# Four-layer cross-attention with gating and normalization over groups of sequences

A Trainium2 kernel in raw Bass, and a series of changes to it. Each change is traced through the code, then its result is given.

The kernel processes 16 groups of 8 sequences, with a software pipeline in which one loop trip runs the chain of group j + 1 and the finish (last attention layer and output) of group j. Every engine but the sync engine walks the same list of steps from `order`, and each step does only that engine's share. Eight PSUM banks are dealt out in rotation to three classes of tiles; `bank_filled` counts the fills of a bank, `O` tiles excepted, and `emptied` makes the tensor engine wait for the signal of the previous tile's reader. The tensor engine does matmuls and transposes, the scalar and vector engines evacuate PSUM, and GpSimd normalizes probabilities and computes reciprocal roots. The sync engine loads inputs and stores results, with semaphores guarding the staging buffers.

## The inputs

The reference program's inputs, by name, type and shape:

~~~text
x: float32 [128, 64, 128]
ctx_1024: float32 [128, 64, 128]
L0_xattn_Wq: float32 [128, 128]
L0_xattn_bq: float32 [128]
L0_xattn_Wk: float32 [128, 128]
L0_xattn_bk: float32 [128]
L0_xattn_Wv: float32 [128, 128]
L0_xattn_bv: float32 [128]
L0_xattn_Wo: float32 [128, 128]
L0_xattn_bo: float32 [128]
L0_xattn_ln1_g: float32 [128]
L0_xattn_ln1_b: float32 [128]
L0_xattn_W1: float32 [128, 512]
L0_xattn_b1: float32 [512]
L0_xattn_W2: float32 [512, 128]
L0_xattn_b2: float32 [128]
L0_xattn_ln2_g: float32 [128]
L0_xattn_ln2_b: float32 [128]
L1_xattn_Wq: float32 [128, 128]
L1_xattn_bq: float32 [128]
L1_xattn_Wk: float32 [128, 128]
L1_xattn_bk: float32 [128]
L1_xattn_Wv: float32 [128, 128]
L1_xattn_bv: float32 [128]
L1_xattn_Wo: float32 [128, 128]
L1_xattn_bo: float32 [128]
L1_xattn_W1: float32 [128, 512]
L1_xattn_b1: float32 [512]
L1_xattn_W2: float32 [512, 128]
L1_xattn_b2: float32 [128]
L2_xattn_Wt: float32 [128, 128]
L2_xattn_bt: float32 [128]
L2_xattn_Wv: float32 [128, 128]
L2_xattn_bv: float32 [128]
L2_xattn_Wg: float32 [128, 256]
L2_xattn_bg: float32 [128]
L2_xattn_gamma: float32 [128]
L2_xattn_beta: float32 [128]
L3_xattn_wq: float32 [128, 1024]
L3_xattn_wk: float32 [128, 1024]
L3_xattn_wv: float32 [128, 1024]
L3_xattn_wo: float32 [1024, 128]
L3_xattn_norm_w: float32 [128]
~~~

## The kernel

This version passes the check below. Parts that the changes do not touch are left out, as marked.

~~~python
from contextlib import ExitStack
import concourse.bass as bass
from concourse import mybir
F32 = mybir.dt.float32
BF16 = mybir.dt.bfloat16
ALU = mybir.AluOpType
ACT = mybir.ActivationFunctionType
AX = mybir.AxisListType
P = 128
B, L = 128, 64
GB = 8
TOK = GB * L
CH = TOK // P
G = B // GB
FT = 4
PAIRS = 8
LN_EPS = 1e-5
RMS_EPS = 1e-6
SCALE8 = 8.0 ** -0.5
NBANK = 8
NSLOT = 4
NSLOT_T = 2
DEPTH = 4
VEC = {n: i for i, n in enumerate(
# ... lines 25 to 27 left out
SQ = ["Wq0", "Wk0", "Wv0", "Wo0", "Wq1", "Wk1", "Wv1", "Wo1", "WtT", "WvisT", "WgtT", "WgvT"]
WCOL = {n: i * P for i, n in enumerate(SQ)}
# ... lines 30 to 34 left out
WCOLS = _at
CCOL = {"ident": 0, "causal": 128, "m_sa": 192, "m_c": 196, "m_a": 200, "m_v": 202}
CCOLS = 202 + 128
def order(phase):
    chain = [("load",)]
    for l in range(2):
        chain += [("qk", l), ("v", l)] + [("att", l, s) for s in range(GB + DEPTH)] + [("attout", l)]
        if l == 0:
            chain += [("lnT", 0), ("lnZ", 0), ("lnF", 0)]
        chain += [("ffn", l)]
        if l == 0:
            chain += [("lnT", 1), ("lnZ", 1), ("lnF", 1)]
    chain += [("vis",), ("tp",), ("agree",), ("gate", 0), ("gate", 1), ("gate", 2),
              ("lnT", 2), ("lnZ", 2), ("lnY",), ("lnF", 2)]
    last = GB + DEPTH - 1
    finish = [("q3", p) for p in range(PAIRS)] + [("att3", s) for s in range(GB + DEPTH)] \
        + [("out3", k) for k in range(CH)]
    finish_after = {("load",): 2, ("qk", 0): 2, ("v", 0): 2, ("att", 0, 0): 2, ("att", 0, last): 1,
                    ("attout", 0): 1, ("lnT", 0): 1, ("lnZ", 0): 1, ("lnF", 0): 1, ("ffn", 0): 1,
                    ("lnT", 1): 1, ("lnZ", 1): 1, ("lnF", 1): 1, ("qk", 1): 1, ("v", 1): 1,
                    ("att", 1, last): 1, ("attout", 1): 2, ("ffn", 1): 2}
    kv = [("k3", p) for p in range(PAIRS)] + [("v3", b) for b in range(GB)]
    kv_after = {("vis",): 1, ("tp",): 1, ("agree",): 2, ("gate", 0): 2, ("gate", 1): 2, ("gate", 2): 1,
                ("lnT", 2): 2, ("lnZ", 2): 3, ("lnY",): 2}
    if phase == "last":
        return finish
    weave(chain, kv, kv_after)
    if phase == "body":
        weave(chain, finish, finish_after)
    return chain
def weave(steps, fillers, after):
    assert sum(after.values()) == len(fillers)
    fillers = list(fillers)
    for step, n in after.items():
        i = steps.index(step) + 1
        steps[i:i] = fillers[:n]
        del fillers[:n]
def tiles_of(step):
# ... lines 73 to 79 left out
    if kind == "att":
        _, l, s = step
        return ([("S", l, s)] if s < GB else []) + ([("PT", l, s - 3)] if 0 <= s - 3 < GB else []) \
            + ([("O", l, (s - DEPTH) // 4)] if s >= DEPTH and (s - DEPTH) % 4 == 0 else [])
    if kind == "attout":
        return [("o", step[1])]
    if kind in ("lnT", "lnF"):
        return [step]
    if kind == "ffn":
        return [("h", step[1], j) for j in range(FT)] + [("f", step[1])]
    if kind == "vis":
        return ["vis", "gv"]
    if kind == "tp":
        return ["tp"]
    if kind == "agree":
        return ["gp", "ag"]
    if kind in ("gate", "lnZ", "lnY"):
        return []
    if kind == "out3":
        return ["y3"] if step[1] == 0 else []
    if kind in ("k3", "v3", "q3"):
        return [step]
    if kind == "att3":
        s = step[1]
        return ([("PT3", s - 3)] if 0 <= s - 3 < GB else []) + ([("O3", s - DEPTH)] if s >= DEPTH else []) \
            + ([("S3", s)] if s < GB else [])
    raise KeyError(kind)
def read_by(tile):
    kind, rest = (tile, ()) if isinstance(tile, str) else (tile[0], tile[1:])
    if kind in ("S", "PT"):
        return {"S": "exp_ready", "PT": "probT_ready"}[kind], GB * rest[0] + rest[1] + 1
    if kind in ("q", "k"):
        return {"q": "qm_ready", "k": "km_ready"}[kind], rest[0] + 1
    if kind in ("v", "O"):
        return {"v": "vm_ready", "O": "ctx_half"}[kind], 2 * rest[0] + rest[1] + 1
    if kind in ("o", "f"):
        return "f_ready", 2 * rest[0] + (1 if kind == "o" else 2)
    if kind == "h":
        return "h_ready", FT * rest[0] + rest[1] + 1
    if kind == "lnT":
        return "z_ready", rest[0] + 1
    if kind == "lnF":
        return ("ln_out", rest[0] + 1) if rest[0] < 2 else ("ynT_ready", 1)
    if kind in ("k3", "v3", "q3", "S3", "PT3", "O3"):
        name = {"S3": "exp3_ready", "PT3": "prob3T_ready", "O3": "ctx3_ready"}.get(kind, kind + "_ready")
        return name, rest[0] + 1
    return {"xT": "xT_ready", "cT": "cT_ready", "vis": "vis_ready", "gv": "gv_ready", "tp": "tp_ready",
            "gp": "gate_b", "ag": "centred", "y3": "out_ready"}[kind], 1
FINISH_TILES = ("q3", "S3", "PT3", "O3", "y3")
BANKS = {"chain": (0, 1, 2, 3), "fill": (4, 5, 6), "values": (7,)}
def banks_for(tile):
    if tile[0] == "O":
        return "values"
    return "fill" if tile[0] in ("k3", "v3") or is_finish(tile) else "chain"
def is_finish(tile):
    return (tile if isinstance(tile, str) else tile[0]) in FINISH_TILES
class Signal:
    def __init__(self, sem, per_group):
        self.sem, self.per_group = sem, per_group
    def __call__(self, group, n):
        return self.sem, group * self.per_group + n
class Turn:
    ON_BANK, BANK = {}, {}
    TILES = {ph: [t for s in order(ph) for t in tiles_of(s)] for ph in ("first", "body", "last")}
    def __init__(self, phase, j=0):
        self.phase, self.j = phase, j
        self.chain = {"first": 0, "body": j + 1, "last": None}[phase]
        self.finish = {"first": None, "body": j, "last": G - 1}[phase]
        self.before = {"first": lambda b: 0,
                       "body": lambda b: self.uses("first", b) + j * self.uses("body", b),
                       "last": lambda b: self.uses("first", b) + (G - 1) * self.uses("body", b)}[phase]
    def bank_in(self, phase, tile):
        banks = BANKS[banks_for(tile)]
        tiles = [t for t in self.TILES[phase] if banks_for(t) == banks_for(tile)]
        return banks[(tiles.index(tile) - len(tiles)) % len(banks)]
    def on_bank(self, phase, b):
        if (phase, b) not in self.ON_BANK:
            self.ON_BANK[phase, b] = [t for t in self.TILES[phase] if self.bank_in(phase, t) == b]
        return self.ON_BANK[phase, b]
    def fillings(self, phase, b):
        return [t for t in self.on_bank(phase, b) if t[0] != "O"]
    def uses(self, phase, b):
        return len(self.fillings(phase, b))
    def bank(self, tile):
        if (self.phase, tile) not in self.BANK:
            self.BANK[self.phase, tile] = self.bank_in(self.phase, tile)
        return self.BANK[self.phase, tile]
    def filled(self, tile):
        b = self.bank(tile)
        return self.before(b) + self.fillings(self.phase, b).index(tile) + 1
    def previous(self, tile):
        b = self.bank(tile)
        tiles = self.on_bank(self.phase, b)
        i = tiles.index(tile)
        if i:
            old = tiles[i - 1]
            return old, self.finish if is_finish(old) else self.chain
        if self.phase == "first":
            return None, None
        old = self.on_bank("body", b)[-1]
        assert not is_finish(old) and old == self.on_bank("first", b)[-1]
        return old, self.finish
def xattn_sequence_kernel(nc, x, ctx_in, weights, vectors, gamma_rows, beta_rows, constants, out):
    with ExitStack() as stack:
        def sb(name, shape, dt=F32):
            return stack.enter_context(nc.sbuf_tensor(name, shape, dt))
        def sem(name):
            return stack.enter_context(nc.semaphore(name))
# ... lines 188 to 201 left out
        def w(name, c0=0, n=P):
            return wt[:, WCOL[name] + c0:WCOL[name] + c0 + n]
        def v(name):
            return vec[:, VEC[name]:VEC[name] + 1]
        def c(name, k=0, n=1):
            return cst[:, CCOL[name] + k:CCOL[name] + k + n]
# ... lines 208 to 243 left out
        Q3 = sb("Q3", [P, PAIRS, GB, L])
        K3 = sb("K3", [P, PAIRS, GB, 2, L])
        V3 = sb("V3", [P, GB, PAIRS, 2, L])
        psum = [stack.enter_context(nc.psum_tensor(f"bank{i}", [P, 512], F32)) for i in range(NBANK)]
        bank_filled = [sem(f"bank_filled{i}") for i in range(NBANK)]
        signals = {}
        def signal(name, per_group):
            signals[name] = Signal(sem(name), per_group)
            return signals[name]
        x_loaded = signal("x_loaded", 32)
        y_out_free = signal("y_out_free", 16)
        out_ready = signal("out_ready", 1)
        xT_ready = signal("xT_ready", 1)
        cT_ready = signal("cT_ready", 1)
        qm_ready = signal("qm_ready", 2)
        km_ready = signal("km_ready", 2)
        vm_ready = signal("vm_ready", 4)
# ... lines 261 to 318 left out
        def emptied(turn, tile):
            old, group = turn.previous(tile)
            if old is None:
                return None
            name, n = read_by(old)
            return signals[name](group, n)
        def filled(turn, tile):
            return bank_filled[turn.bank(tile)], turn.filled(tile)
        def run(eng, steps):
            for s in order("first"):
                steps(Turn("first"), s)
            with eng.Fori(0, G - 1) as j:
                turn = Turn("body", j)
                for s in order("body"):
                    steps(turn, s)
            for s in order("last"):
                steps(Turn("last"), s)
        block = stack.enter_context(nc.Block())
        @block.sync
        def _(sp):
            sp.dma_start(wt[:, :], weights).then_inc(setup_loaded, 16)
            for dst, src in ((vec, vectors), (cst, constants), (gamma, gamma_rows)):
                sp.dma_start(dst[:, :], src).then_inc(setup_loaded, 16)
            sp.dma_start(beta[:, :], beta_rows).then_inc(y_out_free.sem, 16)
            def load(group):
                rows = x[bass.ds(group * TOK, TOK), :].rearrange("(c p) f -> p c f", p=P)
                sp.dma_start(x_in[:, :, :], rows).then_inc(x_loaded.sem, 16)
                rows = ctx_in[bass.ds(group * TOK, TOK), :].rearrange("(c p) f -> p c f", p=P)
                sp.dma_start(c_in[:, :, :], rows).then_inc(x_loaded.sem, 16)
            def store(group):
                sp.wait_ge(*out_ready(group, 1))
                rows = out[bass.ds(group * TOK, TOK), :].rearrange("(c p) f -> p c f", p=P)
                sp.dma_start(rows, y_out[:, :, :]).then_inc(y_out_free.sem, 16)
            load(0)
            sp.wait_ge(*xT_ready(0, 1))
            sp.wait_ge(*cT_ready(0, 1))
            load(1)
            with sp.Fori(0, G - 2) as j:
                store(j)
                sp.wait_ge(*xT_ready(j + 1, 1))
                sp.wait_ge(*cT_ready(j + 1, 1))
                load(j + 2)
            store(G - 2)
            store(G - 1)
            sp.wait_ge(y_out_free.sem, 16 * (G + 1))
        @block.tensor
        def _(pe):
            pe.wait_ge(setup_loaded, 16 * 4)
            pe.wait_ge(setup_done, 2)
            def fill(turn, tile, last):
                last.then_inc(bank_filled[turn.bank(tile)], 1)
            def mm(o, lhsT, rhs, start=True, stop=True):
                return nc.tensor.matmul(o, lhsT, rhs, start=start, stop=stop, skip_group_check=True)
            def linear(turn, tile, wname, src, c0=0):
                if emptied(turn, tile):
                    pe.wait_ge(*emptied(turn, tile))
                o = psum[turn.bank(tile)]
                fill(turn, tile, mm(o[:, :], w(wname, c0), src))
            def transpose4(turn, tile, src):
                if emptied(turn, tile):
                    pe.wait_ge(*emptied(turn, tile))
                o = psum[turn.bank(tile)]
                for k in range(CH):
                    last = nc.tensor.transpose(o[:, k * P:(k + 1) * P], src(k), ident)
                fill(turn, tile, last)
            def attention(turn, g, s, sm, n0, S_, PT_, scores, values):
                if s < GB and sm is not softmax3:
                    scores(s)
                if 0 <= s - 1 < GB:
                    b = s - 1
                    o = psum[turn.bank((*S_, b))]
                    pe.wait_ge(*sm.max_ready(g, n0 + b + 1))
                    mm(o[:, :], ident_b[:, :], sm.negmax[:, b % NSLOT, :].unsqueeze(2).broadcast_to([P, 8, L]),
                       start=False).then_inc(sm.shifted.sem, 1)
                if 0 <= s - 3 < GB:
                    b = s - 3
                    pe.wait_ge(*sm.norm_ready(g, n0 + b + 1))
                    pr = sm.prob[:, b % NSLOT].rearrange("p c k -> p (c k)")
                    transpose4(turn, (*PT_, b), lambda k: pr[:, k * P:(k + 1) * P])
                if s >= DEPTH:
                    b = s - DEPTH
                    pe.wait_ge(*sm.probT_ready(g, n0 + b + 1))
                    values(b)
                if s < GB and sm is softmax3:
                    scores(s)
            def steps(turn, step):
                kind, g = step[0], turn.chain
                if kind == "load":
                    pe.wait_ge(*x_loaded(g, 32))
                    transpose4(turn, "xT", lambda k: x_in[:, k, :])
                    transpose4(turn, "cT", lambda k: c_in[:, k, :])
                elif kind == "qk":
                    l = step[1]
                    if l == 0:
# ... lines 413 to 430 left out
                elif kind == "att":
                    l, s = step[1], step[2]
                    def scores(b):
                        if b == 0:
                            pe.wait_ge(*qm_ready(g, l + 1))
                            pe.wait_ge(*km_ready(g, l + 1))
                        tile = ("S", l, b)
                        if emptied(turn, tile):
                            pe.wait_ge(*emptied(turn, tile))
                        o = psum[turn.bank(tile)]
                        if l == 0:
                            mm(o[:, :], ident_b[:, :], causal_b[:, :].unsqueeze(1).broadcast_to([P, 8, L]),
                               stop=False)
                        for k in range(2):
                            last = mm(o[:, 256 * k:256 * (k + 1)],
                                      Qm[:, b, 2 * k:2 * k + 2, :].rearrange("p a q -> p (a q)"),
                                      Km[:, b, :, :].rearrange("p c k -> p (c k)"),
                                      start=(l == 1 and k == 0))
                        fill(turn, tile, last)
                    def values(b):
                        tile = ("O", l, b // 4)
                        if b == 0:
                            pe.wait_ge(*vm_ready(g, 2 * l + 2))
                        if b % 4 == 0 and emptied(turn, tile):
                            pe.wait_ge(*emptied(turn, tile))
                        o = psum[turn.bank(tile)]
                        for t in range(4):
                            last = mm(o[32 * t:32 * t + 32, (b % 4) * P:(b % 4 + 1) * P],
                                      Vm[:, b, 32 * t:32 * t + 32], softmax01.probT[:, b % NSLOT_T, t, :])
                        last.then_inc(pv_done.sem, 1)
# ... lines 461 to 471 left out
                elif kind == "lnF":
                    if step[1] < 2:
                        pe.wait_ge(*z_ready(g, step[1] + 1))
                    else:
                        pe.wait_ge(*yn_ready(g, 1))
                    transpose4(turn, step, lambda k: z[:, k, :])
                elif kind == "ffn":
# ... lines 479 to 492 left out
                elif kind == "vis":
                    pe.wait_ge(*pooled_ready(g, 1))
                    if emptied(turn, "vis"):
                        pe.wait_ge(*emptied(turn, "vis"))
                    o = psum[turn.bank("vis")]
                    fill(turn, "vis", mm(o[:, 0:GB], w("WvisT"), pooled[:, :]))
                    pe.wait_ge(*vis_ready(g, 1))
                    if emptied(turn, "gv"):
                        pe.wait_ge(*emptied(turn, "gv"))
                    o = psum[turn.bank("gv")]
                    fill(turn, "gv", mm(o[:, 0:GB], w("WgvT"), vis[:, :]))
                elif kind == "tp":
                    pe.wait_ge(*f_ready(g, 4))
                    linear(turn, "tp", "WtT", x1T[:, :])
                elif kind == "agree":
                    pe.wait_ge(*tp_ready(g, 1))
                    linear(turn, "gp", "WgtT", tpT[:, :])
# ... lines 510 to 525 left out
                elif kind == "q3":
                    pe.wait_ge(*ynT_ready(turn.finish, 1))
                    linear(turn, step, "wq3", ynT[:, :], step[1] * P)
                elif kind == "att3":
                    g3, s = turn.finish, step[1]
                    def scores3(b):
                        if b == 0:
                            pe.wait_ge(*q3_ready(g3, PAIRS))
                            pe.wait_ge(*k3_ready(g3, PAIRS))
                            pe.wait_ge(*v3_ready(g3, GB))
                        tile = ("S3", b)
# ... lines 537 to 558 left out
                elif kind == "out3":
                    k = step[1]
                    if k == 0:
                        pe.wait_ge(*ctx3_ready(turn.finish, GB))
                        pe.wait_ge(*emptied(turn, "y3"))
                    o = psum[turn.bank("y3")]
                    for p in range(PAIRS):
                        last = mm(o[:, k * P:(k + 1) * P],
                                  Q3[:, p, 2 * k:2 * k + 2, :].rearrange("p b q -> p (b q)"),
                                  w("wo3", p * P), start=(p == 0), stop=(p == PAIRS - 1))
                    if k == CH - 1:
                        fill(turn, "y3", last)
            run(pe, steps)
        @block.scalar
        def _(act):
            act.wait_ge(setup_loaded, 16 * 4)
            act.wait_ge(setup_done, 2)
            def steps(turn, step):
                kind, g = step[0], turn.chain
                if kind == "load":
                    act.wait_ge(*filled(turn, "xT"))
                    o = psum[turn.bank("xT")]
                    nc.scalar.activation(xT[:, :], o[:, :], ACT.Identity).then_inc(xT_ready.sem, 1)
                elif kind == "qk":
                    l = step[1]
                    tile = ("q", l)
                    act.wait_ge(*filled(turn, tile))
                    o = psum[turn.bank(tile)]
                    for k in range(4):
# ... lines 588 to 590 left out
                elif kind in ("att", "att3"):
# ... lines 592 to 594 left out
                    S_, PT_ = (("S3",), ("PT3",)) if three else (("S", step[1]), ("PT", step[1]))
                    if 0 <= s - 1 < GB:
                        b = s - 1
                        act.wait_ge(*sm.shifted(grp, n0 + b + 1))
                        o = psum[turn.bank((*S_, b))]
                        nc.scalar.activation(sm.prob[:, b % NSLOT].rearrange("p c k -> p (c k)"), o[:, :], ACT.Exp,
                                             scale=sm.scale).then_inc(sm.exp_ready.sem, 1)
                    if 0 <= s - 3 < GB:
                        b = s - 3
                        tile = (*PT_, b)
                        act.wait_ge(*filled(turn, tile))
                        if not three and n0 + b >= NSLOT_T:
                            act.wait_ge(*pv_done(grp, n0 + b + 1 - NSLOT_T))
                        o = psum[turn.bank(tile)]
                        nc.scalar.activation(sm.probT[:, b % NSLOT_T].rearrange("p t q -> p (t q)"), o[:, :],
                                             ACT.Identity).then_inc(sm.probT_ready.sem, 1)
                    if three and s >= DEPTH:
                        b = s - DEPTH
                        tile = ("O3", b)
                        act.wait_ge(*filled(turn, tile))
                        o = psum[turn.bank(tile)]
                        nc.scalar.activation(
# ... lines 617 to 619 left out
                elif kind == "lnF":
                    n = step[1]
                    act.wait_ge(*filled(turn, step))
                    o = psum[turn.bank(step)]
                    if n < 2:
# ... lines 625 to 630 left out
                elif kind == "lnZ" and step[1] == 2:
                    act.wait_ge(*y_ready(g, 1))
                    for k in range(CH):
                        last = nc.scalar.activation(sq[:, k, :], y[:, k, :], ACT.Square, scale=P ** -0.5,
                                                    accum_out=msum[:, k:k + 1])
                    last.then_inc(square_done.sem, 1)
                elif kind == "ffn":
                    l = step[1]
                    for j in range(FT):
                        tile = ("h", l, j)
                        act.wait_ge(*filled(turn, tile))
                        o = psum[turn.bank(tile)]
                        nc.scalar.activation(hT[:, j, :], o[:, :], ACT.Relu if l == 0 else ACT.Gelu_apprx_tanh,
                                             bias=v(f"b1_{l}_{j}")).then_inc(h_ready.sem, 1)
                elif kind == "tp":
                    act.wait_ge(*filled(turn, "tp"))
                    o = psum[turn.bank("tp")]
                    nc.scalar.activation(tpT[:, :], o[:, :], ACT.Identity, bias=v("bt")).then_inc(tp_ready.sem, 1)
                elif kind == "gate" and step[1] == 0:
                    act.wait_ge(*centred(g, 1))
                    nc.scalar.activation(route[:, :], agree_in[:, :], ACT.Exp, scale=2.0)\
                        .then_inc(agree_exp.sem, 1)
                elif kind == "gate" and step[1] == 1:
                    act.wait_ge(*gate_b(g, 1))
                    nc.scalar.activation(gate[:, :], tpT[:, :], ACT.Tanh, bias=bg_half[:, 0:1], scale=0.5)\
                        .then_inc(gate_ready.sem, 1)
                elif kind == "q3":
                    p = step[1]
                    act.wait_ge(*filled(turn, step))
                    o = psum[turn.bank(step)]
                    last = nc.scalar.activation(Q3[:, p].rearrange("p b q -> p (b q)"), o[:, :], ACT.Identity)
                    last.then_inc(q3_ready.sem, 1)
                elif kind == "v3":
                    b = step[1]
                    act.wait_ge(*filled(turn, step))
                    o = psum[turn.bank(step)]
                    for c2 in range(2):
                        h = slice(64 * c2, 64 * c2 + 64)
                        last = nc.scalar.activation(V3[h, b, :, c2, :], o[h, :].rearrange("k (p d) -> k p d", p=PAIRS),
                                                    ACT.Identity)
                    last.then_inc(v3_ready.sem, 1)
            run(act, steps)
        @block.gpsimd
        def _(pool):
            pool.memset(V3[:, :, :, :, :], 0.0)
            pool.memset(half[:, :], -0.5)
            pool.memset(ln_eps[:, :], LN_EPS)
            pool.memset(rms_eps[:, :], RMS_EPS)
            pool.memset(ones[:, :], 1.0).then_inc(setup_done, 1)
            pool.wait_ge(setup_done, 2)
            def steps(turn, step):
                kind, g = step[0], turn.chain
                if kind in ("att", "att3"):
                    three = kind == "att3"
                    s = step[-1]
                    sm, grp, n0 = (softmax3, turn.finish, 0) if three else (softmax01, g, GB * step[1])
                    if 0 <= s - 2 < GB:
                        b = s - 2
                        pool.wait_ge(*sm.rinv_ready(grp, n0 + b + 1))
                        pr = sm.prob[:, b % NSLOT]
                        ri = sm.rinv[:, b % NSLOT, :].unsqueeze(2).broadcast_to([P, 8, L])
                        nc.gpsimd.tensor_tensor(pr, pr, ri, ALU.mult).then_inc(sm.norm_ready.sem, 1)
                elif kind == "lnT":
                    n = step[1]
                    pool.wait_ge(*mv_ready(g, n + 1))
                    nc.gpsimd.tensor_tensor(var_eps[:, :], mv[:, :, 1], ln_eps[:, :], ALU.add)\
                        .then_inc(var_ready.sem, 1)
                    pool.wait_ge(*var_ready(g, n + 1))
                    nc.gpsimd.tensor_tensor(rstd[:, :], var_eps[:, :], half[:, :], ALU.pow)\
                        .then_inc(rstd_ready.sem, 1)
                elif kind == "lnY":
                    pool.wait_ge(*square_done(g, 1))
                    nc.gpsimd.tensor_tensor(ms_eps[:, :], msum[:, :], rms_eps[:, :], ALU.add)\
                        .then_inc(ms_ready.sem, 1)
                    pool.wait_ge(*ms_ready(g, 1))
                    nc.gpsimd.tensor_tensor(rms[:, :], ms_eps[:, :], half[:, :], ALU.pow)\
                        .then_inc(rms_ready.sem, 1)
            run(pool, steps)
        @block.vector
        def _(dve):
            dve.memset(K3[:, :, :, :, :], 0.0)
            dve.wait_ge(setup_loaded, 16 * 4)
            dve.tensor_copy(ident_b[:, :], ident)
            dve.tensor_copy(causal_b[:, :], c("causal", 0, L))
            for l in range(2):
                dve.tensor_scalar(bqm[:, l, :], c("m_sa", 0, 4), v(f"bq{l}"), None, ALU.mult)
            dve.tensor_scalar(bg_half[:, :], v("bg"), 0.5, None, ALU.mult).then_inc(setup_done, 1)
            dve.wait_ge(setup_done, 2)
            def seqs(ap):
                return ap.rearrange("p (b q) -> p b q", b=GB)
            def over_tokens(ap):
                return ap[:, :].unsqueeze(2).broadcast_to([P, GB, L])
            def steps(turn, step):
                kind, g = step[0], turn.chain
                if kind == "load":
                    dve.wait_ge(*filled(turn, "cT"))
                    o = psum[turn.bank("cT")]
                    nc.vector.tensor_copy(cT[:, :], o[:, :]).then_inc(cT_ready.sem, 1)
                elif kind == "qk":
                    l = step[1]
                    dve.wait_ge(*filled(turn, ("k", l)))
                    o = psum[turn.bank(("k", l))]
                    for k in range(4):
# ... lines 734 to 736 left out
                elif kind == "v":
                    l = step[1]
                    for hf in range(2):
                        dve.wait_ge(*filled(turn, ("v", l, hf)))
                        o = psum[turn.bank(("v", l, hf))]
                        last = nc.vector.tensor_tensor(
# ... lines 743 to 745 left out
                elif kind in ("att", "att3"):
# ... lines 747 to 749 left out
                    if s < GB:
                        b = s
                        tile = ("S3", b) if three else ("S", step[1], b)
                        dve.wait_ge(*filled(turn, tile))
                        o = psum[turn.bank(tile)]
                        nc.vector.tensor_reduce(sm.negmax[:, b % NSLOT, :], o[:, :].rearrange("p (c k) -> p c k", c=8),
                                                AX.X, ALU.max, negate=True).then_inc(sm.max_ready.sem, 1)
                    if 0 <= s - 1 < GB:
                        b = s - 1
                        dve.wait_ge(*sm.exp_ready(grp, n0 + b + 1))
                        nc.vector.tensor_reduce(sm.sums[:, b % NSLOT, :], sm.prob[:, b % NSLOT], AX.X, ALU.add)\
                            .then_inc(sm.sum_ready.sem, 1)
                        dve.wait_ge(*sm.sum_ready(grp, n0 + b + 1))
                        if n0 + b >= NSLOT:
                            dve.wait_ge(*sm.norm_ready(grp, n0 + b + 1 - NSLOT))
                        nc.vector.reciprocal(sm.rinv[:, b % NSLOT, :], sm.sums[:, b % NSLOT, :])\
                            .then_inc(sm.rinv_ready.sem, 1)
                    if not three and s >= DEPTH and (s - DEPTH) % 4 == 3:
                        l, hf = step[1], (s - DEPTH) // 4
# ... lines 769 to 776 left out
                elif kind == "attout":
                    l = step[1]
                    if l == 0:
                        dve.wait_ge(*ctx_half(g, 2))
                        nc.vector.memset(aT[:, :, 0:1], 0.0).then_inc(aT_ready.sem, 1)
                    dve.wait_ge(*filled(turn, ("o", l)))
                    o = psum[turn.bank(("o", l))]
                    nc.vector.scalar_tensor_tensor(fT[:, :], o[:, :], v(f"bo{l}"), (xT if l == 0 else x2T)[:, :],
                                                   ALU.add, ALU.add).then_inc(f_ready.sem, 1)
                elif kind == "lnT":
                    n = step[1]
                    dve.wait_ge(*filled(turn, step))
                    o = psum[turn.bank(step)]
                    for k in range(CH):
# ... lines 791 to 797 left out
                elif kind == "lnZ":
# ... lines 799 to 802 left out
                    for k in range(CH):
                        last = nc.vector.tensor_scalar(z[:, k, :], o[:, k * P:(k + 1) * P], mv[:, k, 0:1],
                                                       rstd[:, k:k + 1], ALU.subtract, ALU.mult)
                    last.then_inc(z_ready.sem, 1)
                    if n == 2:
                        dve.wait_ge(*z_ready(g, 3))
                        nc.vector.tensor_tensor(y[:, :, :], z[:, :, :],
                                                gamma[:, :].unsqueeze(1).broadcast_to([P, CH, P]), ALU.mult)\
                            .then_inc(y_a.sem, 1)
                        dve.wait_ge(*y_a(g, 1))
                        dve.wait_ge(y_out_free.sem, 16)
                        nc.vector.tensor_tensor(y[:, :, :], y[:, :, :],
                                                beta[:, :].unsqueeze(1).broadcast_to([P, CH, P]), ALU.add)\
                            .then_inc(y_ready.sem, 1)
                elif kind == "lnY":
                    dve.wait_ge(*y_ready(g, 1))
                    dve.wait_ge(*rms_ready(g, 1))
                    for k in range(CH):
                        last = nc.vector.tensor_scalar(z[:, k, :], y[:, k, :], rms[:, k:k + 1], None, ALU.mult)
                    last.then_inc(yn_ready.sem, 1)
                elif kind == "ffn":
                    l = step[1]
                    dve.wait_ge(*filled(turn, ("f", l)))
                    o = psum[turn.bank(("f", l))]
                    if l == 0:
                        nc.vector.scalar_tensor_tensor(fT[:, :], o[:, :], v("b2_0"), x1T[:, :], ALU.add, ALU.add)\
                            .then_inc(f_ready.sem, 1)
                    else:
                        nc.vector.scalar_tensor_tensor(x1T[:, :], o[:, :], v("b2_1"), fT[:, :], ALU.add, ALU.add)\
                            .then_inc(f_ready.sem, 1)
                elif kind == "vis":
                    dve.wait_ge(*cT_ready(g, 1))
                    nc.vector.tensor_reduce(pooled[:, :], seqs(cT[:, :]), AX.X, ALU.add)\
                        .then_inc(pooled_ready.sem, 1)
                    dve.wait_ge(*filled(turn, "vis"))
                    o = psum[turn.bank("vis")]
                    nc.vector.tensor_scalar(vis[:, :], o[:, 0:GB], 1.0 / L, v("bvis"), ALU.mult, ALU.add)\
                        .then_inc(vis_ready.sem, 1)
                    dve.wait_ge(*filled(turn, "gv"))
                    o = psum[turn.bank("gv")]
                    nc.vector.tensor_copy(gv[:, :], o[:, 0:GB]).then_inc(gv_ready.sem, 1)
                elif kind == "agree":
                    dve.wait_ge(*tp_ready(g, 1))
                    dve.wait_ge(*vis_ready(g, 1))
                    nc.vector.tensor_tensor(seqs(agree_in[:, :]), seqs(tpT[:, :]), over_tokens(vis), ALU.mult)\
                        .then_inc(agree_in_ready.sem, 1)
                elif kind == "gate" and step[1] == 0:
                    dve.wait_ge(*filled(turn, "ag"))
                    o = psum[turn.bank("ag")]
                    nc.vector.tensor_reduce(amax[:, :], seqs(o[:, :]), AX.X, ALU.max).then_inc(amax_ready.sem, 1)
# ... lines 853 to 855 left out
                elif kind == "gate" and step[1] == 1:
# ... lines 857 to 867 left out
                    dve.wait_ge(*gate_a(g, 1))
                    dve.wait_ge(*filled(turn, "gp"))
                    o = psum[turn.bank("gp")]
                    nc.vector.tensor_tensor(tpT[:, :], o[:, :], fT[:, :], ALU.add).then_inc(gate_b.sem, 1)
                elif kind == "gate" and step[1] == 2:
                    dve.wait_ge(*gate_ready(g, 1))
                    nc.vector.scalar_tensor_tensor(gate[:, :], gate[:, :], 1.0, route[:, :], ALU.add, ALU.mult)\
                        .then_inc(gate_c.sem, 1)
                    dve.wait_ge(*gate_c(g, 1))
                    nc.vector.tensor_tensor(seqs(gate[:, :]), seqs(gate[:, :]), over_tokens(vis), ALU.mult)\
                        .then_inc(gate_d.sem, 1)
                    dve.wait_ge(*gate_d(g, 1))
                    nc.vector.scalar_tensor_tensor(fT[:, :], gate[:, :], 0.5, x1T[:, :], ALU.mult, ALU.add)\
                        .then_inc(f_ready.sem, 1)
                elif kind == "k3":
                    p = step[1]
                    dve.wait_ge(*filled(turn, step))
                    o = psum[turn.bank(step)]
                    for c2 in range(2):
                        h = slice(64 * c2, 64 * c2 + 64)
                        last = nc.vector.tensor_copy(K3[h, p, :, c2, :], o[h, :].rearrange("d (b k) -> d b k", b=GB))
                    last.then_inc(k3_ready.sem, 1)
                elif kind == "out3" and step[1] == CH - 1:
                    dve.wait_ge(*filled(turn, "y3"))
                    o = psum[turn.bank("y3")]
                    dve.wait_ge(*y_out_free(turn.finish, 16))
                    nc.vector.tensor_tensor(y_out[:, :, :], o[:, :].rearrange("p (c f) -> p c f", c=CH),
                                            y[:, :, :], ALU.add).then_inc(out_ready.sem, 1)
            run(dve, steps)
def kernel(**inputs):
    import numpy as np
    import concourse.bacc as bacc
    from concourse.bass_utils import run_bass_kernel_spmd
    a = {k: np.asarray(val) for k, val in inputs.items()}
    l0, l1, l2, l3 = (lambda n: a["L0_xattn_" + n]), (lambda n: a["L1_xattn_" + n]), \
        (lambda n: a["L2_xattn_" + n]), (lambda n: a["L3_xattn_" + n])
    def rows_to_columns(m):
        n = m.shape[0] // P
        return m.reshape(n, P, m.shape[1]).transpose(1, 0, 2).reshape(P, -1)
# ... lines 907 to 939 left out
    args = [nc.dram_tensor("in_" + n, m.shape, mybir.dt.from_np(m.dtype), kind="ExternalInput").ap()
            for n, m in arrays.items()]
    args.append(nc.dram_tensor("out", (B * L, P), F32, kind="ExternalOutput").ap())
# ... lines 943 to 946 left out
~~~

## The check

Each version is built for the chip and then run in the instruction-level simulator with its race detector on. The run must end, and the outputs must be finite and agree with the reference within bounds. A version can fail by a data race (a PSUM bank conflict among them), a semaphore race, a deadlock, NaN or inf, wrong values, a read of memory that it has not written, or a refusal by the build. The simulator fills memory that was never written with NaN and refuses most reads of bytes that still belong to an earlier tile.

## Change 1, to the kernel above

~~~diff
--- before.py
+++ after.py
@@ -101,8 +101,8 @@
         return [step]
     if kind == "att3":
         s = step[1]
-        return ([("PT3", s - 3)] if 0 <= s - 3 < GB else []) + ([("O3", s - DEPTH)] if s >= DEPTH else []) \
-            + ([("S3", s)] if s < GB else [])
+        return ([("S3", s)] if s < GB else []) + ([("PT3", s - 3)] if 0 <= s - 3 < GB else []) \
+            + ([("O3", s - DEPTH)] if s >= DEPTH else [])
     raise KeyError(kind)
 def read_by(tile):
     kind, rest = (tile, ()) if isinstance(tile, str) else (tile[0], tile[1:])
@@ -251,7 +251,7 @@
             signals[name] = Signal(sem(name), per_group)
             return signals[name]
         x_loaded = signal("x_loaded", 32)
-        y_out_free = signal("y_out_free", 16)
+        out_stored = signal("out_stored", 16)
         out_ready = signal("out_ready", 1)
         xT_ready = signal("xT_ready", 1)
         cT_ready = signal("cT_ready", 1)
@@ -337,9 +337,8 @@
         @block.sync
         def _(sp):
             sp.dma_start(wt[:, :], weights).then_inc(setup_loaded, 16)
-            for dst, src in ((vec, vectors), (cst, constants), (gamma, gamma_rows)):
+            for dst, src in ((vec, vectors), (cst, constants), (gamma, gamma_rows), (beta, beta_rows)):
                 sp.dma_start(dst[:, :], src).then_inc(setup_loaded, 16)
-            sp.dma_start(beta[:, :], beta_rows).then_inc(y_out_free.sem, 16)
             def load(group):
                 rows = x[bass.ds(group * TOK, TOK), :].rearrange("(c p) f -> p c f", p=P)
                 sp.dma_start(x_in[:, :, :], rows).then_inc(x_loaded.sem, 16)
@@ -348,7 +347,7 @@
             def store(group):
                 sp.wait_ge(*out_ready(group, 1))
                 rows = out[bass.ds(group * TOK, TOK), :].rearrange("(c p) f -> p c f", p=P)
-                sp.dma_start(rows, y_out[:, :, :]).then_inc(y_out_free.sem, 16)
+                sp.dma_start(rows, y_out[:, :, :]).then_inc(out_stored.sem, 16)
             load(0)
             sp.wait_ge(*xT_ready(0, 1))
             sp.wait_ge(*cT_ready(0, 1))
@@ -360,10 +359,10 @@
                 load(j + 2)
             store(G - 2)
             store(G - 1)
-            sp.wait_ge(y_out_free.sem, 16 * (G + 1))
+            sp.wait_ge(out_stored.sem, 16 * G)
         @block.tensor
         def _(pe):
-            pe.wait_ge(setup_loaded, 16 * 4)
+            pe.wait_ge(setup_loaded, 16 * 5)
             pe.wait_ge(setup_done, 2)
             def fill(turn, tile, last):
                 last.then_inc(bank_filled[turn.bank(tile)], 1)
@@ -571,7 +570,7 @@
             run(pe, steps)
         @block.scalar
         def _(act):
-            act.wait_ge(setup_loaded, 16 * 4)
+            act.wait_ge(setup_loaded, 16 * 5)
             act.wait_ge(setup_done, 2)
             def steps(turn, step):
                 kind, g = step[0], turn.chain
@@ -709,7 +708,7 @@
         @block.vector
         def _(dve):
             dve.memset(K3[:, :, :, :, :], 0.0)
-            dve.wait_ge(setup_loaded, 16 * 4)
+            dve.wait_ge(setup_loaded, 16 * 5)
             dve.tensor_copy(ident_b[:, :], ident)
             dve.tensor_copy(causal_b[:, :], c("causal", 0, L))
             for l in range(2):
@@ -810,7 +809,6 @@
                                                 gamma[:, :].unsqueeze(1).broadcast_to([P, CH, P]), ALU.mult)\
                             .then_inc(y_a.sem, 1)
                         dve.wait_ge(*y_a(g, 1))
-                        dve.wait_ge(y_out_free.sem, 16)
                         nc.vector.tensor_tensor(y[:, :, :], y[:, :, :],
                                                 beta[:, :].unsqueeze(1).broadcast_to([P, CH, P]), ALU.add)\
                             .then_inc(y_ready.sem, 1)
@@ -890,7 +888,7 @@
                 elif kind == "out3" and step[1] == CH - 1:
                     dve.wait_ge(*filled(turn, "y3"))
                     o = psum[turn.bank("y3")]
-                    dve.wait_ge(*y_out_free(turn.finish, 16))
+                    dve.wait_ge(out_stored.sem, 16 * turn.finish)
                     nc.vector.tensor_tensor(y_out[:, :, :], o[:, :].rearrange("p (c f) -> p c f", c=CH),
                                             y[:, :, :], ALU.add).then_inc(out_ready.sem, 1)
             run(dve, steps)
~~~

The change lists `S3` ahead of `PT3` and `O3` in the `att3` branch of `tiles_of`, loads `beta` under `setup_loaded`, and replaces `y_out_free` with `out_stored`, which counts only stores. Two things are to be checked: whether the tile order still agrees, bank by bank, with the order in which `attention` fills the banks, and whether the new semaphore counts protect `beta` and `y_out`.

For `softmax3`, `attention` fills in the order `PT3`, `O3`, `S3`, while the list now runs `S3`, `PT3`, `O3`. An `att3` step lists at most three tiles, and `bank_in` deals the fill class out in rotation over banks 4, 5 and 6, so the tiles of one step lie on different banks. On any one bank only the order of steps counts, and the fills keep it. From step 5 to 7 each `S3` follows the `S3` of `s - 1`; at steps 4 and 8 `PT3` does. Both need `exp3_ready` of `s - 1`, whose shift matmul stands earlier in the same call, so the count can be reached.

Five DMAs add 16 each to `setup_loaded`, and `16 * 5` needs all of them, `beta` included, before the vector engine enters its steps. For group f the write of `y_out` waits for `16 * turn.finish`, which is stores 0 to f - 1. Store f is issued only after `out_ready`, behind that wait, so no two stores share the count in flight. The final `16 * G` equals 16 stores.

Verdict: it passes the check.

Result: the version passed the check.

## Change 2, to the kernel above

~~~diff
--- before.py
+++ after.py
@@ -38,24 +38,25 @@
 def order(phase):
     chain = [("load",)]
     for l in range(2):
-        chain += [("qk", l), ("v", l)] + [("att", l, s) for s in range(GB + DEPTH)] + [("attout", l)]
+        chain += [("qk", l), ("v", l)] + [("pool",), ("vis",), ("gv",)] * (1 - l) +  [("att", l, s) for s in range(GB + DEPTH)] + [("attout", l)]
         if l == 0:
             chain += [("lnT", 0), ("lnZ", 0), ("lnF", 0)]
         chain += [("ffn", l)]
         if l == 0:
             chain += [("lnT", 1), ("lnZ", 1), ("lnF", 1)]
-    chain += [("vis",), ("tp",), ("agree",), ("gate", 0), ("gate", 1), ("gate", 2),
+    chain += [("tp",), ("agree",), ("gate", 0), ("gate", 1), ("gate", 2),
               ("lnT", 2), ("lnZ", 2), ("lnY",), ("lnF", 2)]
     last = GB + DEPTH - 1
     finish = [("q3", p) for p in range(PAIRS)] + [("att3", s) for s in range(GB + DEPTH)] \
         + [("out3", k) for k in range(CH)]
-    finish_after = {("load",): 2, ("qk", 0): 2, ("v", 0): 2, ("att", 0, 0): 2, ("att", 0, last): 1,
-                    ("attout", 0): 1, ("lnT", 0): 1, ("lnZ", 0): 1, ("lnF", 0): 1, ("ffn", 0): 1,
-                    ("lnT", 1): 1, ("lnZ", 1): 1, ("lnF", 1): 1, ("qk", 1): 1, ("v", 1): 1,
-                    ("att", 1, last): 1, ("attout", 1): 2, ("ffn", 1): 2}
+    finish_after = {("load",): 3, ("qk", 0): 3, ("v", 0): 2,
+                    ("att", 0, last - 2): 1, ("att", 0, last - 1): 1, ("att", 0, last): 1,
+                    ("attout", 0): 1, ("lnT", 0): 2, ("lnZ", 0): 1, ("lnF", 0): 1, ("ffn", 0): 1,
+                    ("lnT", 1): 2, ("lnZ", 1): 1, ("lnF", 1): 1, ("qk", 1): 1,
+                    ("att", 1, last - 2): 1, ("att", 1, last - 1): 1}
     kv = [("k3", p) for p in range(PAIRS)] + [("v3", b) for b in range(GB)]
-    kv_after = {("vis",): 1, ("tp",): 1, ("agree",): 2, ("gate", 0): 2, ("gate", 1): 2, ("gate", 2): 1,
-                ("lnT", 2): 2, ("lnZ", 2): 3, ("lnY",): 2}
+    kv_after = {("att", 1, last): 1, ("attout", 1): 1, ("ffn", 1): 1, ("tp",): 1, ("agree",): 2,
+                ("gate", 0): 2, ("gate", 1): 2, ("gate", 2): 1, ("lnT", 2): 2, ("lnZ", 2): 2, ("lnY",): 1}
     if phase == "last":
         return finish
     weave(chain, kv, kv_after)
@@ -88,12 +89,14 @@
     if kind == "ffn":
         return [("h", step[1], j) for j in range(FT)] + [("f", step[1])]
     if kind == "vis":
-        return ["vis", "gv"]
+        return ["vis"]
+    if kind == "gv":
+        return ["gv"]
     if kind == "tp":
         return ["tp"]
     if kind == "agree":
         return ["gp", "ag"]
-    if kind in ("gate", "lnZ", "lnY"):
+    if kind in ("gate", "lnZ", "lnY", "pool"):
         return []
     if kind == "out3":
         return ["y3"] if step[1] == 0 else []
@@ -327,7 +330,7 @@
         def run(eng, steps):
             for s in order("first"):
                 steps(Turn("first"), s)
-            with eng.Fori(0, G - 1) as j:
+            with nc.Fori(0, G - 1, engines=(eng.engine,), hint_back_edge=True) as j:
                 turn = Turn("body", j)
                 for s in order("body"):
                     steps(turn, s)
@@ -496,6 +499,7 @@
                         pe.wait_ge(*emptied(turn, "vis"))
                     o = psum[turn.bank("vis")]
                     fill(turn, "vis", mm(o[:, 0:GB], w("WvisT"), pooled[:, :]))
+                elif kind == "gv":
                     pe.wait_ge(*vis_ready(g, 1))
                     if emptied(turn, "gv"):
                         pe.wait_ge(*emptied(turn, "gv"))
@@ -660,6 +664,15 @@
                     o = psum[turn.bank(step)]
                     last = nc.scalar.activation(Q3[:, p].rearrange("p b q -> p (b q)"), o[:, :], ACT.Identity)
                     last.then_inc(q3_ready.sem, 1)
+                elif kind == "k3":
+                    p = step[1]
+                    act.wait_ge(*filled(turn, step))
+                    o = psum[turn.bank(step)]
+                    for c2 in range(2):
+                        h = slice(64 * c2, 64 * c2 + 64)
+                        last = nc.scalar.activation(K3[h, p, :, c2, :], o[h, :].rearrange("d (b k) -> d b k", b=GB),
+                                                    ACT.Identity)
+                    last.then_inc(k3_ready.sem, 1)
                 elif kind == "v3":
                     b = step[1]
                     act.wait_ge(*filled(turn, step))
@@ -810,7 +823,6 @@
                                                 gamma[:, :].unsqueeze(1).broadcast_to([P, CH, P]), ALU.mult)\
                             .then_inc(y_a.sem, 1)
                         dve.wait_ge(*y_a(g, 1))
-                        dve.wait_ge(y_out_free.sem, 16)
                         nc.vector.tensor_tensor(y[:, :, :], y[:, :, :],
                                                 beta[:, :].unsqueeze(1).broadcast_to([P, CH, P]), ALU.add)\
                             .then_inc(y_ready.sem, 1)
@@ -838,6 +850,7 @@
                     o = psum[turn.bank("vis")]
                     nc.vector.tensor_scalar(vis[:, :], o[:, 0:GB], 1.0 / L, v("bvis"), ALU.mult, ALU.add)\
                         .then_inc(vis_ready.sem, 1)
+                elif kind == "gv":
                     dve.wait_ge(*filled(turn, "gv"))
                     o = psum[turn.bank("gv")]
                     nc.vector.tensor_copy(gv[:, :], o[:, 0:GB]).then_inc(gv_ready.sem, 1)
@@ -879,14 +892,6 @@
                     dve.wait_ge(*gate_d(g, 1))
                     nc.vector.scalar_tensor_tensor(fT[:, :], gate[:, :], 0.5, x1T[:, :], ALU.mult, ALU.add)\
                         .then_inc(f_ready.sem, 1)
-                elif kind == "k3":
-                    p = step[1]
-                    dve.wait_ge(*filled(turn, step))
-                    o = psum[turn.bank(step)]
-                    for c2 in range(2):
-                        h = slice(64 * c2, 64 * c2 + 64)
-                        last = nc.vector.tensor_copy(K3[h, p, :, c2, :], o[h, :].rearrange("d (b k) -> d b k", b=GB))
-                    last.then_inc(k3_ready.sem, 1)
                 elif kind == "out3" and step[1] == CH - 1:
                     dve.wait_ge(*filled(turn, "y3"))
                     o = psum[turn.bank("y3")]
~~~

The change splits `vis` into `vis` and `gv` steps placed before layer-0 attention, adds a `pool` step, redistributes the fillers, hints the loop's back edge, moves the `k3` copies to the scalar engine, and drops a `y_out_free` wait. Two things are to be checked: whether the load of `beta` is ordered before its first read, and whether `K3` and its banks stay correctly ordered with the new writer.

`sp.dma_start(beta[:, :], beta_rows)` is issued ahead of `load(0)` on one queue. `beta` is first read in `lnZ`, long after the vector engine's wait for the `cT` fill, and that fill follows `pe.wait_ge(*x_loaded(g, 32))`. The Trainium skill, "DMA: Bandwidth & Descriptors", states that an SDMA engine's semaphore increment lands only after every earlier write from that engine, and that 128 partitions use all 16 engines. `beta` and both input loads span 128 partitions, so a count of 32 covers `beta` without the dropped wait.

The `k3` copy now stands only under `act`. Its second activation raises `k3_ready`, eight times per group against `k3_ready(g3, PAIRS)`, and `read_by` names that signal for the bank's next fill. The vector engine's zeroing of `K3` precedes its `setup_done` increment, and `act` waits for 2. The last of the 24 finish steps stands directly after `("att", 1, last - 1)` and the first `k3` follows `("att", 1, last)`. Matmuls complete in program order, so the wait on `filled` also puts the old reads of `K3` before the overwrite.

Verdict: it passes the check.

Result: the version passed the check.

## Change 3, on top of change 2

~~~diff
--- before.py
+++ after.py
@@ -823,15 +823,15 @@
                                                 gamma[:, :].unsqueeze(1).broadcast_to([P, CH, P]), ALU.mult)\
                             .then_inc(y_a.sem, 1)
                         dve.wait_ge(*y_a(g, 1))
+                        dve.wait_ge(y_out_free.sem, 16)
                         nc.vector.tensor_tensor(y[:, :, :], y[:, :, :],
                                                 beta[:, :].unsqueeze(1).broadcast_to([P, CH, P]), ALU.add)\
                             .then_inc(y_ready.sem, 1)
-                elif kind == "lnY":
-                    dve.wait_ge(*y_ready(g, 1))
-                    dve.wait_ge(*rms_ready(g, 1))
-                    for k in range(CH):
-                        last = nc.vector.tensor_scalar(z[:, k, :], y[:, k, :], rms[:, k:k + 1], None, ALU.mult)
-                    last.then_inc(yn_ready.sem, 1)
+                        dve.wait_ge(*y_ready(g, 1))
+                        dve.wait_ge(*rms_ready(g, 1))
+                        for k in range(CH):
+                            last = nc.vector.tensor_scalar(z[:, k, :], y[:, k, :], rms[:, k:k + 1], None, ALU.mult)
+                        last.then_inc(yn_ready.sem, 1)
                 elif kind == "ffn":
                     l = step[1]
                     dve.wait_ge(*filled(turn, ("f", l)))
@@ -850,7 +850,6 @@
                     o = psum[turn.bank("vis")]
                     nc.vector.tensor_scalar(vis[:, :], o[:, 0:GB], 1.0 / L, v("bvis"), ALU.mult, ALU.add)\
                         .then_inc(vis_ready.sem, 1)
-                elif kind == "gv":
                     dve.wait_ge(*filled(turn, "gv"))
                     o = psum[turn.bank("gv")]
                     nc.vector.tensor_copy(gv[:, :], o[:, 0:GB]).then_inc(gv_ready.sem, 1)
~~~

The change restores the `y_out_free` wait before `beta` is read, moves the vector engine's `lnY` work into its `lnZ` branch, and its `gv` copy into its `vis` branch. Two things are to be checked: whether `rms_ready` can be reached while the vector engine waits for it in `lnZ`, and whether the `gv` bank can be filled while the vector engine waits for it in `vis`.

In `lnZ` with `n == 2` the vector engine raises `y_ready` and then waits for `rms_ready(g, 1)`. GpSimd raises that in its own `lnY` step after `square_done(g, 1)` and `ms_ready`. The scalar engine raises `square_done` in its `lnZ` step, whose only wait is `y_ready`. The two fillers after `("lnZ", 2)` are `v3` steps, which involve neither the vector engine nor GpSimd, and the scalar engine reaches its squares before them. No link of this chain comes back to the waiting vector engine, so `rms_ready` arrives. The restored wait for 16 on `y_out_free` is met by the `beta` load alone.

In `vis` the vector engine raises `vis_ready` before it waits for `filled(turn, "gv")`. `order` places `("vis",)` and `("gv",)` next to each other, so after the `vis` fill the tensor engine waits only for `vis_ready` and `emptied(turn, "gv")`. The chain class rotates over four banks, so the previous tile of that bank is three before `vis`, from a step earlier than `pool`, with its reader already past. The bank is filled, and `gv_ready` still rises once per group.

Verdict: it passes the check.

Result: the version passed the check.

## Change 4, on top of change 1

~~~diff
--- before.py
+++ after.py
@@ -381,7 +381,7 @@
                     last = nc.tensor.transpose(o[:, k * P:(k + 1) * P], src(k), ident)
                 fill(turn, tile, last)
             def attention(turn, g, s, sm, n0, S_, PT_, scores, values):
-                if s < GB and sm is not softmax3:
+                if s < GB:
                     scores(s)
                 if 0 <= s - 1 < GB:
                     b = s - 1
@@ -398,8 +398,6 @@
                     b = s - DEPTH
                     pe.wait_ge(*sm.probT_ready(g, n0 + b + 1))
                     values(b)
-                if s < GB and sm is softmax3:
-                    scores(s)
             def steps(turn, step):
                 kind, g = step[0], turn.chain
                 if kind == "load":
~~~

The change makes `attention` call `scores(s)` at the start of each step for `softmax3` too, instead of at the end. Two things are to be checked: whether the `exp3_ready` count that an `S3` fill waits for can be reached from tensor-engine work issued before that fill, and whether the fills of each bank still occur in the order that `tiles_of` gives.

The body has 49 fill tiles on three banks, and steps 4 to 7 each list `S3`, `PT3`, `O3`. `("S3", 5)` has index 16 and `("S3", 4)` index 13, so both lie on bank 4, `(16 - 49) % 3 = 0`. By `previous` and `read_by` the fill of `("S3", 5)` waits for the fifth `exp3_ready`. That exponential waits on `sm.shifted` for b = 4, which the `sm.negmax` matmul raises under `if 0 <= s - 1 < GB` in step 5, now after `scores(s)`. The Trainium skill, "TensorE: Matmul & The Clock Gate", has matmuls start in program order. The tensor engine therefore holds the fifth shift behind a wait for the fifth exponential, while the scalar engine waits for that shift. The circle closes in the first trip, with the vector engine waiting for the bank 4 fill.

Steps 3 and 4 still pass: `("S3", 3)` and `("S3", 4)` follow `("S3", 0)` and `("S3", 2)`, shifted in steps 1 and 3. The fills now follow the list exactly, bank by bank, which does not remove the circle.

Verdict: it deadlocks.

Result: the version deadlocked.

~~~text
DeadlockException: Deadlock detected!
simulate(): machine quiescent with 43 timeline(s) still parked — deadlock:
  core 0 I-2024: parked on SemWait { wait: SyncWait { sync_type: semaphore, id: 164, ant_name: Some("shifted3"), wait_mode: sem_ge_reg, wait_value: None, wait_reg: Some("Activation_tmp_2021") }, receive_overhead_ns: 8 }
  core 0 I-2026: parked on DeviceAcquire { device: Engine { engine: Activation, component: WAIT_STAGE }, role: OTHER, parts: DeviceParts { mask: 65535, mode: 0 } }
  core 0 I-2411: parked on SemWait { wait: SyncWait { sync_type: semaphore, id: 123, ant_name: Some("mv_ready"), wait_mode: sem_ge_reg, wait_value: None, wait_reg: Some("Pool_tmp_2408") }, receive_overhead_ns: 35 }
[cut]
~~~

## Change 5, on top of change 2

~~~diff
--- before.py
+++ after.py
@@ -823,6 +823,7 @@
                                                 gamma[:, :].unsqueeze(1).broadcast_to([P, CH, P]), ALU.mult)\
                             .then_inc(y_a.sem, 1)
                         dve.wait_ge(*y_a(g, 1))
+                        dve.wait_ge(y_out_free.sem, 16)
                         nc.vector.tensor_tensor(y[:, :, :], y[:, :, :],
                                                 beta[:, :].unsqueeze(1).broadcast_to([P, CH, P]), ALU.add)\
                             .then_inc(y_ready.sem, 1)
@@ -842,7 +843,7 @@
                     else:
                         nc.vector.scalar_tensor_tensor(x1T[:, :], o[:, :], v("b2_1"), fT[:, :], ALU.add, ALU.add)\
                             .then_inc(f_ready.sem, 1)
-                elif kind == "vis":
+                elif kind == "pool":
                     dve.wait_ge(*cT_ready(g, 1))
                     nc.vector.tensor_reduce(pooled[:, :], seqs(cT[:, :]), AX.X, ALU.add)\
                         .then_inc(pooled_ready.sem, 1)
~~~

The change restores the `y_out_free` wait before `beta` is read and renames the vector engine's `vis` branch to `pool`, so that its whole body runs at the `pool` step. Two things are to be checked: whether the `vis` bank can be filled while the vector engine waits for it in `pool`, and whether that `y_out_free` count is reached only once `beta` has landed.

At the `pool` step the vector engine reduces into `pooled`, raises `pooled_ready`, and then waits for `filled(turn, "vis")`. The tensor engine has no work at `pool` and goes straight to `("vis",)`, since `order` places `pool`, `vis` and `gv` side by side and the fillers after `("v", 0)` come before `pool`. There it waits for `pooled_ready(g, 1)`, already raised, and for `emptied(turn, "vis")`. The bank's previous tile is four chain tiles back, from a step before `pool`, so its reader does not stand behind the waiting vector engine. The matmul fills the bank, the vector engine writes `vis` and raises `vis_ready` once, and the tensor engine's `gv` step can pass. The `gv` copy keeps its own step.

`y_out_free` receives 16 from the `beta` load and 16 from each store. Store 0 waits for `out_ready(0, 1)`, raised by the `out3` step of the first loop trip, after group 0's `lnZ`. At the first read of `beta` only its own load can have contributed, so a count of 16 means that all of `beta` has landed.

Verdict: it passes the check.

Result: the version passed the check.
